# A change to a kernel

A Trainium2 kernel in raw Bass. Each change is traced through the code before it is run; then its result is given, and at the end why.

## The inputs

The reference program's inputs, by name, type and shape:

~~~text
x: float32 [3125, 64]
src: int32 [53125]
dst: int32 [53125]
edge_attr_8: float32 [53125, 8]
L0_gnn_Wq: float32 [64, 64]
L0_gnn_bq: float32 [64]
L0_gnn_Wk: float32 [64, 64]
L0_gnn_bk: float32 [64]
L0_gnn_Wv: float32 [64, 64]
L0_gnn_bv: float32 [64]
L0_gnn_Wo: float32 [64, 64]
L0_gnn_bo: float32 [64]
L1_gnn_W_P_w: float32 [64, 128]
L1_gnn_W_P_b: float32 [128]
L1_gnn_W_pos: float32 [1, 128]
L1_gnn_qT: float32 [2, 128, 128]
L1_gnn_kT: float32 [2, 128, 128]
L1_gnn_vT: float32 [2, 128, 128]
L1_gnn_ln_scale: float32 [2, 128]
L1_gnn_ln_bias: float32 [2, 128]
L1_gnn_inv_w: float32 [128, 64]
L1_gnn_inv_b: float32 [64]
~~~

## The kernel

This version passes the check below. Parts that the changes do not touch are left out, as marked.

~~~python
from contextlib import ExitStack
import concourse.bass as bass
from concourse import mybir
P = 128
N = 3125
E = 53125
D0, H0 = 64, 8
DM, H1 = 128, 4
LAYERS = 2
NB = -(-N // P)
NPAD = NB * P
TG = 4
SLOTS = 4
RING = 10
HI = 32
W0P = 2 + H0
VW0 = D0 + H0
PB = 512 // VW0
BIG = 1.0e38
CB = 4
EC = -(-E // P)
TAIL = E - (EC - 1) * P
EG = 4
NEG = EC // EG
QUAD = 4
NQ = NEG // QUAD
T = 440
NG = T // TG
BC = 8
FAR = -1000
EARLY, BESIDE, BETWEEN = 96, 1, 8
PC = EC // 4
C = -(-NB // CB)
OWN = [(c, range(c * CB, min(c * CB + CB, NB))) for c in range(C)]
FIRST = [OWN[C - 1]] + OWN[:C - 1]
assert NB % CB == 1 and N % P and EC % (EG * QUAD) == 0 and NPAD - N < P
assert T * P + P > E + NB * (P - 1) and T % BC == 0 and BC % TG == 0
assert EC % 4 == 0 and EARLY <= PC and EARLY + NQ * BESIDE + BETWEEN < EC
def build(nc, x, src, dst, edge_attr, wq, bq, wk, bk, wv, bv, wo, bo, wp, wpb, wpos, qT, kT, vT,
          ln_scale, ln_bias, inv_w, inv_b, out):
    f32, i32, f16, bf16 = mybir.dt.float32, mybir.dt.int32, mybir.dt.float16, mybir.dt.bfloat16
    ALU = mybir.AluOpType
    ACT = mybir.ActivationFunctionType
    AX = mybir.AxisListType
    ds = bass.ds
    ctx = ExitStack()
    with ctx:
        def sb(name, shape, dt=f32):
            return ctx.enter_context(nc.sbuf_tensor(name, shape, dt))
        def dram(name, shape, dt=f32):
            return nc.dram_tensor(name, shape, dt, kind="Internal").ap()
        def sem(name):
            return ctx.enter_context(nc.semaphore(name))
        def sems(name, n):
            return [sem(f"{name}{k}") for k in range(n)]
        sorted_d = dram("sorted_d", [P * T, W0P])
        grouped_d = dram("grouped_d", [P * T, 2], i32)
        segT0_d = dram("segT0_d", [T, P], bf16)
        segT1_d = dram("segT1_d", [T, P], bf16)
        kv0_d = dram("kv0_d", [NPAD, 2 * D0])
        kv1_d = [dram(f"kv1_{l}_d", [NPAD, 2 * DM]) for l in range(LAYERS)]
        ident = sb("ident", [P, P])
        ident16 = sb("ident16", [P, P], f16)
        below = sb("below", [P, P])
        above = sb("above", [P, P])
        after = sb("after", [P, P])
# ... lines 67 to 70 left out
        node = sb("node", [P, 1])
        S0 = sb("S0", [P, T, W0P])
        rows0 = sb("rows0", [P, EC], i32)
        gate0 = sb("gate0", [P, T + 1])
        blk_bc = gate0[:, 0:T]
        seg0 = sb("seg0", [P, T])
        tiles = sb("tiles", [P, T], i32)
        blk0, off0, blk1 = tiles[0:1, :], tiles[32:33, :], tiles[64:65, :]
        span0 = sb("span0", [1, HI], i32)
        pay1 = sb("pay1", [P, EC, 2], i32)
        rows1 = sb("rows1", [P, EC], i32)
        S1 = sb("S1", [P, T, 2], i32)
        seg1 = gate0[:, 0:T]
        arena = sb("arena", [P, T * D0 + 256])
        work = sb("work", [P, 5632])
        def taker(tensor, taken):
            at = [taken]
            def take(*shape, dt=f32):
                size = 1
                for n in shape:
                    size *= n
                words = size if dt in (f32, i32) else -(-size // 2)
                ap = tensor[:, at[0]:at[0] + words]
                at[0] += words
                if dt is not f32:
                    ap = ap.bitcast(dt)[:, 0:size]
                if len(shape) == 2:
                    ap = ap.rearrange("p (a b) -> p a b", a=shape[0])
                if len(shape) == 3:
                    ap = ap.rearrange("p (a b c) -> p a b c", a=shape[0], b=shape[1])
                return ap
            return take
        take = taker(arena, 18944)
        src1, dst1 = take(EC, dt=i32), take(EC, dt=i32)
        digit_i = take(EC, dt=i32)
        khi = take(EC, dt=f16)
        klo, keyc = take(EC), take(EC)
        A16 = take(2, EG, HI, dt=f16)
        B16 = take(2, EG, P, dt=f16)
        AT = take(2, EG, P)[0:HI]
# ... lines 111 to 115 left out
        place, ratio, lane, over = (take(QUAD * EG) for _ in range(4))
        lane_i = take(QUAD * EG, dt=i32)
        cnt, incl, seed = take(P)[0:HI], take(P)[0:HI], take(P)[0:HI]
        look = take(4)[0:HI]
        tiles_i = take(2, dt=i32)[0:HI, 0:1]
        tiles_f, ends0 = (take(1)[0:HI] for _ in range(2))
        ge0 = take(T)[0:HI]
# ... lines 123 to 132 left out
        place_f = take(EC)
        blk_i, place1, hi1, lo1 = (take(EC, dt=i32) for _ in range(4))
        blk_f = take(EC, dt=f16)
        tot1, cnt1, end1, base1, ge1 = take(NB), take(NB), take(NB), take(NB), take(T)[0:NB]
        cnt1_i = take(NB, dt=i32)
        sel1, endp1 = take(NB)[0:NB], take(2)[0:NB, 0:1]
        values = arena[:, 0:T * D0].rearrange("p (t c) -> p t c", c=D0)
# ... lines 140 to 146 left out
        hs, sq = take(NB, D0), take(NB, D0)
        more_kv = [take(TG, 2 * DM) for _ in range(RING - SLOTS)]
        diff = work[:, 0:P]
        take = taker(work, 0)
        RT = take(2, TG * P)
# ... lines 152 to 171 left out
        eps = sb("eps", [P, 1])
        kv = sb("kv", [P, SLOTS, TG, 2 * DM])
        ring = [kv[:, n, :, :] for n in range(SLOTS)] + more_kv
        kv_flat = kv[:, :, :, :].rearrange("p a b c -> p (a b c)")
        hT = kv_flat[0:D0 + 2, 0:NPAD]
        fwd = kv_flat[:, 0:(H0 + 1) * (T + 2)].rearrange("p (h t) -> p h t", h=H0 + 1)
        R = sb("R", [P, SLOTS, TG, P])
# ... lines 179 to 184 left out
        CH = NB * H0 // 2
# ... lines 186 to 191 left out
        PS = ctx.enter_context(nc.psum_tensor("PS", [P, 8 * 512], f32))
# ... lines 193 to 237 left out
        s_w = sem("s_w")
        s_zero = sem("s_zero")
        s_var = sem("s_var")
        s_std = sem("s_std")
# ... lines 242 to 302 left out
        s_add = sem("s_add")
        s_kv0 = sems("s_kv0_", SLOTS)
        s_kv1 = sems("s_kv1_", RING)
        s_segb0 = sems("s_segb0_", 4)
        s_segb1 = sems("s_segb1_", 4)
        vcount = [0]
        def vstep(ins):
            vcount[0] += 1
            ins.then_inc(s_v, 1)
            nc.vector.wait_ge(s_v, vcount[0])
        def since(eng, semaphore, value):
            if value > 0:
                eng.wait_ge(semaphore, value)
        H = banks[0][0:HI, 0:P]
        KEYS = [banks[2 + n][:, 0:P] for n in range(2)]
        LOOK = [banks[4 + n][:, 0:P] for n in range(2)]
        ATP = banks[6].bitcast(f16)[0:HI, 0:EG * P].rearrange("p (j e) -> p j e", j=EG)
        MORE = [banks[n][:, 0:QUAD * EG * 3].rearrange("p (c k) -> p c k", k=3) for n in (1, 7)]
        STARTS = banks[7][0:HI, 0:1]
        BLOCKS0 = banks[7][:, 0:T]
        SPAN = banks[6][0:1, 0:HI]
        COUNTS, BEFORE = banks[7][:, 0:NB], banks[7][:, 32:32 + NB]
        BLOCKS1 = banks[7][:, 0:T]
        def loads_sync(sp):
# ... lines 327 to 337 left out
            sp.wait_ge(s_pat, 1)
            sp.dma_start(sorted_d.rearrange("(p t) w -> p t w", p=P), S0[:, :, :]).then_inc(s_fill, 16)
            sp.dma_start(grouped_d.rearrange("(p t) w -> p t w", p=P), S1[:, :, :]).then_inc(s_fill, 16)
        def sorted_sync(sp):
            sp.wait_ge(s_sc0, 16 * EC)
            sp.wait_ge(s_tab0, 16 * C)
            sp.dma_start(S0[:, :, :], sorted_d.rearrange("(p t) w -> p t w", p=P)).then_inc(s_S, 16)
        iota_h = iota16[:, 0:HI].unsqueeze(1).to_broadcast([P, EG, HI])
        def onehots(g, b):
            cols = slice(g * EG, g * EG + EG)
            nc.vector.tensor_tensor(A16[:, b, :, :], iota_h, khi[:, cols].unsqueeze(2).to_broadcast([P, EG, HI]),
                                    ALU.is_equal)
            for j in range(EG):
                done = nc.vector.tensor_scalar(B16[:, b, j, :], iota16[:, :], klo[:, g * EG + j:g * EG + j + 1],
                                               None, ALU.is_equal)
            done.then_inc(s_oh, 1)
        def keys_vector(dve):
            dve.wait_ge(s_ends, 64)
            vstep(nc.vector.tensor_scalar(digit_i, dst1, 7, None, ALU.logical_shift_right))
            vstep(nc.vector.tensor_copy(khi, digit_i))
            vstep(nc.vector.tensor_scalar(digit_i, dst1, P - 1, None, ALU.bitwise_and))
            vstep(nc.vector.tensor_copy(klo, digit_i))
            nc.vector.tensor_scalar(keyc, dst1, -2048.0, None, ALU.add).then_inc(s_key, 1)
            dve.wait_ge(s_key, 1)
            dve.wait_ge(s_fill, 32)
            nc.vector.tensor_scalar(S0[:, 0:EC, 0:1], dst1.unsqueeze(2), 1.0, None, ALU.add)
            nc.vector.tensor_copy(S0[:, 0:EC, 1:2].bitcast(i32), src1.unsqueeze(2)).then_inc(s_pay, 1)
        def sort_vector(dve):
            for g in range(NEG):
# ... lines 367 to 439 left out
        def sort_tensor(pe):
            nc.tensor.matmul(H, zeros16[:, 0:HI], zeros16, start=True, stop=True, skip_group_check=True)
            def count(b, j):
                return nc.tensor.matmul(H, A16[:, b, j, :], B16[:, b, j, :], start=False,
                                        stop=True, skip_group_check=True)
            for g in range(NEG):
# ... lines 446 to 454 left out
            def transposes(g, b):
                pe.wait_ge(s_oh, NEG + g + 1)
                since(pe, s_ats, g)
                for j in range(EG):
                    done = nc.tensor.transpose(ATP[:, j, :], A16[:, b, j, :], ident16[:, :])
                done.then_inc(s_at, 1)
# ... lines 461 to 489 left out
        def payload_scalar(act):
            act.wait_ge(s_attr, 32)
            act.wait_ge(s_fill, 32)
            nc.scalar.copy(S0[:, 0:EC - 1, 2:W0P], attr[:, 0:EC - 1, :])
            nc.scalar.copy(S0[0:TAIL, EC - 1, 2:W0P], attr[0:TAIL, EC - 1, :]).then_inc(s_pay, 1)
            act.wait_ge(s_pay, 1)
        def sort_scalar(act):
            act.wait_ge(s_key, 1)
            def diagonal(c):
                nc.scalar.activation(diag[:, c % (2 * EG), :], ident16[:, :], ACT.Copy,
                                     scale=keyc[:, c:c + 1]).then_inc(s_diag, 1)
            def transposed(g, b):
                act.wait_ge(s_at, g + 1)
                nc.scalar.copy(AT[:, b, :, :], ATP).then_inc(s_ats, 1)
            def table(n, slot):
                act.wait_ge(s_h, n)
                nc.scalar.copy(Hs[:, slot, :], H).then_inc(s_hs, 1)
# ... lines 507 to 522 left out
        def scatter0_gpsimd(gp, q):
            gp.wait_ge(s_row, q + 1)
            for c in range(q * QUAD * EG, (q + 1) * QUAD * EG):
                n = P if c < EC - 1 else TAIL
                gp.indirect_dma_start(
                    out=sorted_d, out_offset=bass.IndirectOffsetOnAxis(ap=rows0[0:n, c:c + 1], axis=0),
                    in_=S0[0:n, c, :], in_offset=None).then_inc(s_sc0, 16)
        def scatter1_gpsimd(gp, columns):
            for t in columns:
                n = P if t < EC - 1 else TAIL
                if t % PC == 0:
                    gp.wait_ge(s_row1, t // PC + 1)
                gp.indirect_dma_start(
                    out=grouped_d, out_offset=bass.IndirectOffsetOnAxis(ap=rows1[0:n, t:t + 1], axis=0),
                    in_=pay1[0:n, t, :], in_offset=None).then_inc(s_sc1, 16)
        def scatters_gpsimd(gp):
            gp.wait_ge(s_fill, 32)
            scatter1_gpsimd(gp, range(EARLY))
            gp.wait_ge(s_pay, 2)
            at = EARLY
            for q in range(NQ):
                scatter0_gpsimd(gp, q)
                scatter1_gpsimd(gp, range(at, at + BESIDE))
                at += BESIDE
            scatter1_gpsimd(gp, range(at, at + BETWEEN))
        def group_vector(dve):
            vstep(nc.vector.tensor_scalar(blk_i, src1, 7, None, ALU.logical_shift_right))
            vstep(nc.vector.tensor_copy(blk_f, blk_i))
            nc.vector.tensor_scalar(pay1[:, :, 0:1], src1.unsqueeze(2), P - 1, None, ALU.bitwise_and)
            nc.vector.tensor_copy(pay1[:, :, 1:2], dst1.unsqueeze(2))
            nc.vector.memset(ones1, 1.0)
            dve.wait_ge(s_tp, C)
            for b in range(NB):
                done = nc.vector.tensor_scalar(A1[:, b, :], blk_f, float(b), None, ALU.is_equal, ALU.add,
                                               accum_out=tot1[:, b:b + 1])
            done.then_inc(s_tot1, 1)
            dve.wait_ge(s_cnt1, 1)
            vstep(nc.vector.tensor_scalar(cnt1_i, COUNTS, float(P - 1), None, ALU.add))
            vstep(nc.vector.tensor_scalar(cnt1_i, cnt1_i, 7, None, ALU.logical_shift_right))
            vstep(nc.vector.tensor_copy(cnt1, cnt1_i))
            vstep(nc.vector.tensor_tensor_scan(end1, ones[:, 0:NB], cnt1, 0.0, ALU.mult, ALU.add))
            vstep(nc.vector.tensor_tensor(base1, end1, cnt1, ALU.subtract))
            vstep(nc.vector.scalar_tensor_tensor(base1, base1, float(P), BEFORE, ALU.mult, ALU.add))
            vstep(nc.vector.tensor_scalar(base1, base1, -1.0, None, ALU.add))
            vstep(nc.vector.scalar_tensor_tensor(sel1, end1[0:NB, :], 1.0, ident[0:NB, 0:NB], ALU.mult,
                                                 ALU.mult, accum_out=endp1))
            nc.vector.tensor_scalar(ge1, iota_t[0:NB, :], endp1, None, ALU.is_ge).then_inc(s_ge1, 1)
            for n in range(2 * NB + 1):
                group_step(dve, 0, n)
            dve.wait_ge(s_blk1, 1)
            vstep(nc.vector.tensor_scalar(blk1, BLOCKS1[64:65, :], float(NB - 1), None, ALU.min))
        def group_step(dve, k, n):
            cols = slice(k * PC, (k + 1) * PC)
            if n < NB:
                if n == 0:
                    since(dve, s_row1, k)
                    if k == 0:
                        dve.wait_ge(s_tot1, 1)
                nc.vector.tensor_tensor_scan(M1[:, n, :], ones1[:, cols], A1[:, n, cols], base1[:, n:n + 1],
                                             ALU.mult, ALU.add).then_inc(s_scan1, 1)
            elif n < 2 * NB:
                b = n - NB
                if b == 0:
                    dve.wait_ge(s_scan1, (k + 1) * NB)
                    vstep(nc.vector.tensor_copy(base1, M1[:, :, PC - 1]))
                nc.vector.tensor_tensor(M1[:, b, :], M1[:, b, :], A1[:, b, cols], ALU.mult).then_inc(s_place1, 1)
            else:
                dve.wait_ge(s_place1, (k + 1) * NB)
                vstep(nc.vector.tensor_reduce(place_f[:, cols], M1.rearrange("p b t -> p t b"), AX.X, ALU.add))
                vstep(nc.vector.tensor_copy(place1[:, cols], place_f[:, cols]))
                vstep(nc.vector.tensor_scalar(hi1[:, cols], place1[:, cols], 7, None, ALU.logical_shift_right))
                vstep(nc.vector.tensor_scalar(lo1[:, cols], place1[:, cols], P - 1, None, ALU.bitwise_and))
                nc.vector.scalar_tensor_tensor(rows1[:, cols], lo1[:, cols], float(T), hi1[:, cols], ALU.mult,
                                               ALU.add).then_inc(s_row1, 1)
        def group_tensor(pe):
            pe.wait_ge(s_tot1, 1)
            nc.tensor.matmul(COUNTS, ones[:, :], tot1, start=True, stop=True)
            nc.tensor.matmul(BEFORE, above[:, :], tot1, start=True, stop=True).then_inc(s_cnt1, 1)
            pe.wait_ge(s_ge1, 1)
            nc.tensor.matmul(BLOCKS1, ones[0:NB, :], ge1, start=True, stop=True).then_inc(s_blk1, 1)
        s_g = sem("s_g")
        gcount = [0]
        def gstep(ins):
            gcount[0] += 1
            ins.then_inc(s_g, 1)
            nc.gpsimd.wait_ge(s_g, gcount[0])
        def constants_gpsimd(gp):
            kw = dict(allow_small_or_imprecise_dtypes=True)
            nc.gpsimd.memset(src1[:, EC - 1:EC], NPAD)
            nc.gpsimd.memset(dst1[:, EC - 1:EC], NPAD).then_inc(s_tail, 1)
            nc.gpsimd.memset(xs[:, NB - 1:NB, :], 0.0).then_inc(s_zero, 1)
            nc.gpsimd.iota(diff, [[1, P]], base=0, channel_multiplier=-1, **kw)
            nc.gpsimd.iota(iota[:, :], [[1, P]], base=0, channel_multiplier=0, **kw)
            nc.gpsimd.iota(iota16[:, :], [[1, P]], base=0, channel_multiplier=0, **kw)
            nc.gpsimd.iota(iota_t, [[1, T]], base=0, channel_multiplier=0, **kw).then_inc(s_const, 1)
            nc.gpsimd.memset(eps[:, :], 1e-6).then_inc(s_zero, 1)
            nc.gpsimd.memset(S1[:, :, 0:1], FAR)
            nc.gpsimd.memset(S1[:, :, 1:2], 0)
            gstep(nc.gpsimd.memset(S0[:, :, :], 0.0))
            nc.gpsimd.memset(S0[:, :, 0:1], float(FAR)).then_inc(s_pat, 1)
        def constants_vector(dve):
            nc.vector.memset(ones[:, :], 1.0)
            nc.vector.memset(ones16[:, :], 1.0)
            nc.vector.memset(zeros16, 0.0)
            dve.wait_ge(s_const, 1)
            nc.vector.tensor_scalar(ident[:, :], diff, 0.0, None, ALU.is_equal)
            nc.vector.tensor_scalar(ident16[:, :], diff, 0.0, None, ALU.is_equal)
            nc.vector.tensor_scalar(below[:, :], diff, 0.0, None, ALU.is_lt)
            nc.vector.tensor_scalar(after[:, :], diff, 1.0, None, ALU.is_equal)
            nc.vector.tensor_scalar(node[:, :], diff[:, 0:1], -1.0, None, ALU.mult)
            nc.vector.tensor_scalar(above[:, :], diff, 0.0, None, ALU.is_gt).then_inc(s_mask, 1)
            dve.wait_ge(s_mask, 1)
        def load_weights(sp):
            def w(dst_ap, src_ap):
                sp.dma_start(dst_ap, src_ap).then_inc(s_w, 16)
                wcount[0] += 16
            rowv = lambda a: a.rearrange("(o n) -> o n", o=1)
            col = lambda a: a.rearrange("(n o) -> n o", o=1)
            for n, (m, v) in enumerate(((wq, bq), (wk, bk), (wv, bv))):
                w(W0[0:D0, n * D0:(n + 1) * D0], m)
                w(W0[D0:D0 + 1, n * D0:(n + 1) * D0], rowv(v))
            w(Wo[0:D0, :], wo)
            w(Wo[D0:D0 + 1, :], rowv(bo))
            w(Wp[0:D0, :], wp)
            w(Wp[D0:D0 + 1, :], rowv(wpb))
            w(Wp[D0 + 1:D0 + 2, :], wpos)
            for l in range(LAYERS):
                for n, m in enumerate((qT, kT, vT)):
                    w(W1[:, l, n, :], m[l])
                w(lns[:, l:l + 1], col(ln_scale[l]))
                w(lnb[:, l:l + 1], col(ln_bias[l]))
            w(lns_bc[:, :], ln_scale[0].partition_broadcast(P))
            w(lnb_bc[:, :], ln_bias[0].partition_broadcast(P))
            w(invw[:, :], inv_w)
            w(invb[:, :], inv_b.partition_broadcast(P))
        wcount = [0]
        def load_x(sp):
            sp.wait_ge(s_zero, 1)
            full = (NB - 1) * P
            sp.dma_start(xs[:, 0:NB - 1, :], x[0:full].rearrange("(b p) c -> p b c", p=P)).then_inc(s_x, 16)
            sp.dma_start(xs[0:N - full, NB - 1, :], x[full:N]).then_inc(s_x, 16)
        def norm_vector(dve, n, dev_h, dev_sq):
            if n == 0:
                vstep(nc.vector.memset(hT[D0:D0 + 2, :], 1.0))
            vstep(nc.vector.tensor_reduce(mean[:, :], xs[:, :, :], AX.X, ALU.add))
            vstep(nc.vector.tensor_scalar(mean[:, :], mean[:, :], 1.0 / D0, None, ALU.mult))
            vstep(nc.vector.tensor_tensor(dev_h, xs[:, :, :],
                                          mean[:, :].unsqueeze(2).to_broadcast([P, NB, D0]), ALU.subtract))
            vstep(nc.vector.tensor_tensor(dev_sq, dev_h, dev_h, ALU.mult))
            vstep(nc.vector.tensor_reduce(var[:, :], dev_sq, AX.X, ALU.add))
            nc.vector.tensor_scalar(var[:, :], var[:, :], 1.0 / D0, 1e-5, ALU.mult, ALU.add).then_inc(s_var, 1)
            dve.wait_ge(s_std, n + 1)
            vstep(nc.vector.reciprocal(var[:, :], var[:, :]))
            vstep(nc.vector.tensor_tensor(dev_h, dev_h,
                                          var[:, :].unsqueeze(2).to_broadcast([P, NB, D0]), ALU.mult))
            nc.vector.tensor_scalar(dev_h, dev_h, 0.0, None, ALU.max).then_inc(s_hn, 1)
        def norm_scalar(act, n):
            act.wait_ge(s_var, n + 1)
            nc.scalar.activation(var[:, :], var[:, :], ACT.Sqrt).then_inc(s_std, 1)
        def turned_scalar(act, n):
            for c, own in OWN:
                act.wait_ge(s_tp, n * C + c + 1)
                nc.scalar.copy(hT[0:D0, c * CB * P:(own[-1] + 1) * P],
                               banks[c][0:D0, 0:len(own) * P]).then_inc(s_ts, 1)
        def turned_tensor(pe, n, rows_h):
            pe.wait_ge(s_hn, n + 1)
            for c, own in OWN:
                for b in own:
                    done = nc.tensor.transpose(banks[c][0:D0, (b % CB) * P:(b % CB + 1) * P], rows_h[:, b, :],
                                               ident[:, :])
                done.then_inc(s_tp, 1)
            pe.wait_ge(s_ts, (n + 1) * C)
        def project0_tensor(pe):
            pe.wait_ge(s_w, wcount[0])
            for b in range(NB):
                since(pe, s_pjs, b - 3)
                nc.tensor.matmul(banks[b % 4][:, 0:3 * D0], hT[0:D0 + 1, b * P:(b + 1) * P], W0[:, :], start=True,
                                 stop=True).then_inc(s_pj, 1)
        def project0_scalar(act):
            for b in range(NB):
                act.wait_ge(s_pj, b + 1)
                nc.scalar.copy(q0[:, b, :], banks[b % 4][:, 0:D0])
                nc.scalar.copy(kvst[:, b, :], banks[b % 4][:, D0:3 * D0]).then_inc(s_pjs, 1)
        def tables0_sync(sp):
            for c, own in OWN:
                sp.wait_ge(s_pjs, own[-1] + 1)
                sp.dma_start(kv0_d[own[0] * P:(own[-1] + 1) * P].rearrange("(b p) c -> p b c", p=P),
                             kvst[:, own[0]:own[-1] + 1, :]).then_inc(s_tab0, 16)
        def gather0_gpsimd(gp):
            gp.wait_ge(s_tab0, 16 * C)
            gp.wait_ge(s_S, 16)
            for g in range(NG):
                since(gp, s_prod0, g - SLOTS + 1)
                since(gp, s_vc, g - SLOTS + 1)
                for j in range(TG):
                    t = g * TG + j
                    gp.indirect_dma_start(
                        out=kv[:, g % SLOTS, j, 0:2 * D0], out_offset=None, in_=kv0_d,
                        in_offset=bass.IndirectOffsetOnAxis(ap=S0[:, t, 1:2].bitcast(i32), axis=0)
                    ).then_inc(s_kv0[g % SLOTS], 16)
        def seg0_vector(dve):
            dve.wait_ge(s_S, 16)
            nodes = S0[:, :, 0:1].rearrange("p t w -> p (t w)")
            nc.vector.tensor_tensor(seg0[:, :], nodes, blk_bc, ALU.subtract).then_inc(s_seg0, 1)
            dve.wait_ge(s_seg0, 1)
            vstep(nc.vector.tensor_tensor(gate0[:, 1:T], nodes[:, 1:T], nodes[:, 0:T - 1], ALU.is_equal))
            nc.vector.memset(gate0[:, 0:1], -BIG)
            nc.vector.memset(gate0[:, T:T + 1], -BIG)
            nc.vector.tensor_scalar(gate0[:, 1:T], gate0[:, 1:T], 2 * BIG, -BIG, ALU.mult, ALU.add).then_inc(s_gate, 1)
            dve.wait_ge(s_t0, 1)
            nc.vector.tensor_copy(segT, banks[7][0:T // 4, :].rearrange("p (a e) -> p a e", a=4)).then_inc(s_t0s, 1)
        def seg_tensor(pe, seg, ready, turned):
            pe.wait_ge(ready, 1)
            n = T // 4
            for a in range(4):
                done = nc.tensor.transpose(banks[7][0:n, a * P:(a + 1) * P], seg[:, a * n:(a + 1) * n],
                                           ident[:, :])
            done.then_inc(turned, 1)
        def seg0_sync(sp):
            sp.wait_ge(s_t0s, 1)
            sp.dma_start(segT0_d.rearrange("(a p) e -> p a e", a=4), segT).then_inc(s_t0d, 16)
            sp.wait_ge(s_t0d, 16)
        def spread0_sync(sp):
            for u in range(T // BC):
                since(sp, s_RT0, (u - 3) * (BC // TG))
                sp.dma_start(segb[:, u % 4, :], segT0_d[u * BC:(u + 1) * BC, :].rearrange("t e -> (t e)")
                             .partition_broadcast(P)).then_inc(s_segb0[u % 4], 16)
        def a_vector(dve):
            def one_hot_t(g):
                u = g // (BC // TG)
                dve.wait_ge(s_segb0[u % 4], 16 * (u // 4 + 1))
                since(dve, s_qe0, g - 1)
                at = (g % (BC // TG)) * TG * P
                nc.vector.tensor_scalar(RT[:, g % 2, :], segb[:, u % 4, at:at + TG * P], node[:, 0:1], None,
                                        ALU.is_equal).then_inc(s_RT0, 1)
            one_hot_t(0)
            dve.wait_ge(s_span, 1)
            load_spans()
            for g in range(NG):
                if g + 1 < NG:
                    one_hot_t(g + 1)
                dve.wait_ge(s_kv0[g % SLOTS], 16 * TG * (g // SLOTS + 1))
                dve.wait_ge(s_qe0, g + 1)
                since(dve, s_red0, g - 1)
                nc.vector.tensor_tensor(prod[:, g % 2, :, 0:D0], kv[:, g % SLOTS, :, 0:D0],
                                        banks[g % 2][:, 0:TG * D0].rearrange("p (j c) -> p j c", j=TG),
                                        ALU.mult).then_inc(s_prod0, 1)
                dve.wait_ge(s_prod0, g + 1)
                since(dve, s_lg0, g - 1)
                nc.vector.tensor_reduce(red[:, g % 2, :].rearrange("p (j h) -> p j h", j=TG),
                                        prod[:, g % 2, :, 0:D0].rearrange("p j (h d) -> p j h d", h=H0),
                                        AX.X, ALU.add).then_inc(s_red0, 1)
                dve.wait_ge(s_red0, g + 1)
                at = S0[:, g * TG:(g + 1) * TG, 2:W0P]
                nc.vector.scalar_tensor_tensor(
                    at, red[:, g % 2, :].rearrange("p (j h) -> p j h", j=TG), (D0 // H0) ** -0.5, at,
                    ALU.mult, ALU.add).then_inc(s_lg0, 1)
        def load_tensor(table, g, most):
            _, got = nc.values_load_multi_w_load_instructions(
                table[:, g * TG:(g + 1) * TG], min_val=0, max_val=most, engines=[mybir.EngineType.PE])
            return got
        def a_tensor(pe):
            table = q0[:, :, :].rearrange("p b c -> p (b c)")
            for g in range(NG):
                blocks = load_tensor(blk0, g, NB - 1)
                pe.wait_ge(s_RT0, g + 1)
                since(pe, s_prod0, g - 1)
                for j in range(TG):
                    done = nc.tensor.matmul(banks[g % 2][:, j * D0:(j + 1) * D0], RT[:, g % 2, j * P:(j + 1) * P],
                                            table[:, ds(blocks[j] * D0, D0)], start=True, stop=True)
                done.then_inc(s_qe0, 1)
        def a_scalar(act):
            for g in range(NG):
                act.wait_ge(s_kv0[g % SLOTS], 16 * TG * (g // SLOTS + 1))
                nc.scalar.copy(values[:, g * TG:(g + 1) * TG, :], kv[:, g % SLOTS, :, D0:2 * D0]).then_inc(s_vc, 1)
        LGT = S0[:, :, 2:W0P].rearrange("p t h -> p h t")
        places0 = []
        def load_spans():
            _, got = nc.values_load_multi_w_load_instructions(
                span0[0:1, 0:NB + 1], min_val=0, max_val=T, engines=[mybir.EngineType.DVE])
            places0.extend(got)
        def runs(source_f, source_b):
            for h in range(H0):
                nc.vector.tensor_tensor_scan(fwd[:, h, 1:T + 1], gate0[:, 0:T], source_f[:, h, :], -BIG, ALU.min,
                                             ALU.max)
                done = nc.vector.tensor_tensor_scan(bwd[:, h, T:0:-1], gate0[:, T:0:-1], source_b[:, h, ::-1], -BIG,
                                                    ALU.min, ALU.max)
            vstep(done)
        def max_vector(dve):
# ... lines 812 to 816 left out
            done.then_inc(s_clear0, 1)
            nodes = S0[:, :, 0:1].rearrange("p t w -> p w t")
            for line in (fwd, bwd):
                nc.vector.tensor_copy(line[:, H0:H0 + 1, 1:T + 1], nodes)
# ... lines 821 to 868 left out
            def turn(bank, pair):
                for n, rows_h in enumerate(pair):
                    flat = rows_h[:, 0:H0, :].rearrange("p h b -> p (h b)")
                    for k in range(2):
                        done = nc.tensor.transpose(bank[0:CH, (n * 2 + k) * P:(n * 2 + k + 1) * P],
                                                   flat[:, k * CH:(k + 1) * CH], ident[:, :])
                return done
# ... lines 876 to 884 left out
        def max_scalar(act):
            for n in range(2):
                act.wait_ge(s_turn, n + 1)
                nc.scalar.copy(lines[:, 2 * n:2 * n + 2, :, :],
                               banks[(7, 4)[n]][0:CH, :].rearrange("p (k a e) -> p k a e", k=2, a=2)
                               ).then_inc(s_lines, 1)
            act.wait_ge(s_shift, 1)
            at = S0[:, :, 2:W0P]
            nc.scalar.activation(at, at, ACT.Exp).then_inc(s_ex, 1)
            act.wait_ge(s_ex, 1)
        def b_vector(dve):
            dve.wait_ge(s_ex, 1)
            for g in range(NG):
                since(dve, s_sum0, g - SLOTS + 1)
                for j in range(TG):
                    t = g * TG + j
                    done = nc.vector.tensor_scalar(R[:, g % SLOTS, j, :], iota[:, :], seg0[:, t:t + 1], None,
                                                   ALU.is_equal)
                done.then_inc(s_R0, 1)
                since(dve, s_sum0, g - 1)
                nc.vector.tensor_tensor(
                    vw0[:, g % 2, :, 0:D0].rearrange("p j (h d) -> p j h d", h=H0),
                    values[:, g * TG:(g + 1) * TG, :].rearrange("p j (h d) -> p j h d", h=H0),
                    S0[:, g * TG:(g + 1) * TG, 2:W0P].unsqueeze(3).to_broadcast([P, TG, H0, D0 // H0]),
                    ALU.mult).then_inc(s_vw0, 1)
        def b_scalar(act):
            for g in range(NG):
                since(act, s_sum0, g - 1)
                nc.scalar.copy(vw0[:, g % 2, :, D0:VW0], S0[:, g * TG:(g + 1) * TG, 2:W0P]).then_inc(s_wb, 1)
        def b_tensor(pe):
            pe.wait_ge(s_clear0, 1)
            for g in range(NG):
                places = load_tensor(off0, g, 4 * 512 - VW0)
                pe.wait_ge(s_R0, g + 1)
                pe.wait_ge(s_vw0, g + 1)
                pe.wait_ge(s_wb, g + 1)
                for j in range(TG):
                    done = nc.tensor.matmul(PS[:, ds(places[j], VW0)], R[:, g % SLOTS, j, :], vw0[:, g % 2, j, :],
                                            start=False, stop=True, skip_group_check=True)
                done.then_inc(s_sum0, 1)
        PARTS = [(banks[n][:, 0:(min(n * PB + PB, NB) - n * PB) * VW0].rearrange("p (b c) -> p b c", c=VW0),
# ... lines 926 to 946 left out
        def out_tensor(pe):
            for g in range(4):
                for b in range(g * 7, min(g * 7 + 7, NB)):
                    done = nc.tensor.matmul(banks[g][:, (b % 7) * D0:(b % 7 + 1) * D0],
                                            hT[0:D0 + 1, b * P:(b + 1) * P], Wo[:, :], start=True, stop=True)
                done.then_inc(s_o, 1)
        def seg1_vector(dve):
            dve.wait_ge(s_S1, 16)
            nc.vector.tensor_copy(seg1, S1[:, :, 0:1].rearrange("p t w -> p (t w)")).then_inc(s_seg1, 1)
            dve.wait_ge(s_t1, 1)
            nc.vector.tensor_copy(segT, banks[7][0:T // 4, :].rearrange("p (a e) -> p a e", a=4)).then_inc(s_t1s, 1)
        def seg1_sync(sp):
            sp.wait_ge(s_sc1, 16 * EC)
            sp.dma_start(S1[:, :, :], grouped_d.rearrange("(p t) w -> p t w", p=P)).then_inc(s_S1, 16)
            sp.wait_ge(s_t1s, 1)
            sp.dma_start(segT1_d.rearrange("(a p) e -> p a e", a=4), segT).then_inc(s_t1d, 16)
            sp.wait_ge(s_t1d, 16)
        def spread1_sync(sp, l, parts):
            for u in parts:
                n = u + l * (T // BC)
                if n >= 4:
                    sp.wait_ge(s_RT1, (n - 3) * (BC // TG))
                sp.dma_start(segb[:, n % 4, :], segT1_d[u * BC:(u + 1) * BC, :].rearrange("t e -> (t e)")
                             .partition_broadcast(P)).then_inc(s_segb1[n % 4], 16)
        def tables1_sync(sp, l):
            ready = l * NB
            for c, own in (FIRST if l else OWN):
                ready += len(own)
                sp.wait_ge(s_qkv, ready)
                sp.dma_start(kv1_d[l][own[0] * P:(own[-1] + 1) * P].rearrange("(b p) c -> p b c", p=P),
                             qkv[:, own[0]:own[-1] + 1, DM:3 * DM]).then_inc(s_tab1, 16)
        def embed_tensor(pe):
            for c, own in OWN:
                w = len(own) * P
                lo = c * CB * P
                since(pe, s_eTs, c - 1)
                nc.tensor.matmul(banks[c % 2][:, 0:w], Wp[:, :], hT[:, lo:lo + w], start=True,
                                 stop=True).then_inc(s_eT, 1)
                since(pe, s_en, c - 1)
                for b in own:
                    done = nc.tensor.matmul(banks[2 + c % 2][:, (b % CB) * DM:(b % CB + 1) * DM],
                                            hT[:, b * P:(b + 1) * P], Wp[:, :], start=True, stop=True)
                done.then_inc(s_emb, 1)
                project1_tensor(pe, 0, c, own)
        def project1_tensor(pe, l, c, own):
            pe.wait_ge(s_eTs, l * C + c + 1)
            for b in own:
                n = l * NB + b
                since(pe, s_qkv, n - 1)
                nc.tensor.matmul(banks[6 + n % 2][:, 0:3 * DM],
                                 embT[:, c % 2, (b % CB) * P:(b % CB + 1) * P],
                                 W1[:, l, :, :].rearrange("p a n -> p (a n)"), start=True,
                                 stop=True).then_inc(s_pq, 1)
        def project1_scalar(act, l, c, own):
            for b in own:
                n = l * NB + b
                act.wait_ge(s_pq, n + 1)
                nc.scalar.copy(qkv[:, b, :], banks[6 + n % 2][:, 0:3 * DM]).then_inc(s_qkv, 1)
        def embed_scalar(act):
            for c, own in OWN:
                w = len(own) * P
                act.wait_ge(s_eT, c + 1)
                if c >= 2:
                    act.wait_ge(s_pq, OWN[c - 2][1][-1] + 1)
                nc.scalar.copy(embT[:, c % 2, 0:w], banks[c % 2][:, 0:w]).then_inc(s_eTs, 1)
                project1_scalar(act, 0, c, own)
        def embed_vector(dve):
            for c, own in OWN:
                dve.wait_ge(s_emb, c + 1)
                nc.vector.tensor_copy(emb[:, own[0]:own[-1] + 1, :],
                                      banks[2 + c % 2][:, 0:len(own) * DM].rearrange("p (b c) -> p b c", c=DM)
                                      ).then_inc(s_en, 1)
        NUM = PS[:, 0:NB * DM].rearrange("p (b c) -> p b c", c=DM)
        rden1 = rden[:, :, :].rearrange("p b h -> p (b h)")[:, 0:NB * H1]
        rden1_h = rden1.rearrange("p (b h) -> p b h", h=H1)
        DEN = PS[:, NB * DM:NB * (DM + H1)]
        def clear_vector(dve, l):
            dve.wait_ge(s_qkv, (l + 1) * NB)
            for n in range(7):
                done = nc.vector.memset(banks[n], 0.0)
            done.then_inc(s_clear, 1)
        def gather1_gpsimd(gp, l):
            if l == 0:
                gp.wait_ge(s_S1, 16)
            gp.wait_ge(s_tab1, 16 * C * (l + 1))
            for g in range(NG):
                n = l * NG + g
                s = n % RING
                since(gp, s_vw1, n - RING + 1)
                for j in range(TG):
                    t = g * TG + j
                    gp.indirect_dma_start(
                        out=ring[s][:, j, :], out_offset=None, in_=kv1_d[l],
                        in_offset=bass.IndirectOffsetOnAxis(ap=S1[:, t, 1:2], axis=0)).then_inc(s_kv1[s], 16)
        def c_vector(dve, l):
            def one_hot_t(g):
                n = l * NG + g
                if g % (BC // TG) == 0:
                    u = n // (BC // TG)
                    dve.wait_ge(s_segb1[u % 4], 16 * (u // 4 + 1))
                since(dve, s_qe1, n - 1)
                at = (g % (BC // TG)) * TG * P
                nc.vector.tensor_scalar(RT[:, g % 2, :], segb[:, (n // (BC // TG)) % 4, at:at + TG * P],
                                        node[:, 0:1], None, ALU.is_equal).then_inc(s_RT1, 1)
            def logits(g):
                n = l * NG + g
                s = n % RING
                dve.wait_ge(s_kv1[s], 16 * TG * (n // RING + 1))
                dve.wait_ge(s_qe1, n + 1)
                nc.vector.tensor_tensor(prod[:, g % 2, :, :], ring[s][:, :, 0:DM],
                                        banks[7].rearrange("p (j c) -> p j c", j=TG),
                                        ALU.mult).then_inc(s_prod1, 1)
                dve.wait_ge(s_prod1, n + 1)
                since(dve, s_exp1, n - 1)
                nc.vector.tensor_reduce(red[:, g % 2, 0:TG * H1].rearrange("p (j h) -> p j h", j=TG),
                                        prod[:, g % 2, :, :].rearrange("p j (h d) -> p j h d", h=H1),
                                        AX.X, ALU.add).then_inc(s_red1, 1)
                dve.wait_ge(s_red1, n + 1)
                nc.vector.tensor_scalar(red[:, g % 2, 0:TG * H1], red[:, g % 2, 0:TG * H1], -10.0, 10.0,
                                        ALU.max, ALU.min).then_inc(s_clip1, 1)
            def weigh(g):
                n = l * NG + g
                s = n % RING
                dve.wait_ge(s_exp1, n + 1)
                since(dve, s_sum1, n - 2)
                nc.vector.tensor_tensor(
                    vw[:, n % 3, :, :].rearrange("p j (h d) -> p j h d", h=H1),
                    ring[s][:, :, DM:2 * DM].rearrange("p j (h d) -> p j h d", h=H1),
                    wts[:, n % 3, :, :].unsqueeze(3).to_broadcast([P, TG, H1, DM // H1]),
                    ALU.mult).then_inc(s_vw1, 1)
            one_hot_t(0)
            for g in range(NG):
                if g + 1 < NG:
                    one_hot_t(g + 1)
                logits(g)
                if g > 0:
                    weigh(g - 1)
            weigh(NG - 1)
        def c_scalar(act, l):
            def one_hot(g):
                n = l * NG + g
                s = n % SLOTS
                since(act, s_sum1, n - SLOTS + 1)
                for j in range(TG):
                    t = g * TG + j
                    done = nc.scalar.activation(R[:, s, j, :], iota[:, :], ACT.Abs, scale=-1.0,
                                                bias=seg1[:, t:t + 1])
                done.then_inc(s_dist1, 1)
                act.wait_ge(s_dist1, n + 1)
                nc.scalar.activation(R[:, s, :, :], R[:, s, :, :], ACT.Relu, scale=-1.0,
                                     bias=ones[:, 0:1]).then_inc(s_R1, 1)
            if l == 0:
                act.wait_ge(s_seg1, 1)
            one_hot(0)
            for g in range(NG):
                n = l * NG + g
                if g + 1 < NG:
                    one_hot(g + 1)
                act.wait_ge(s_clip1, n + 1)
                since(act, s_sum1, n - 2)
                nc.scalar.activation(wts[:, n % 3, :, :].rearrange("p j h -> p (j h)"),
                                     red[:, g % 2, 0:TG * H1], ACT.Exp).then_inc(s_exp1, 1)
        def c_tensor(pe, l):
            blocks = [None] * 3
            def load(g):
                _, blocks[g % 3] = nc.values_load_multi_w_load_instructions(
                    blk1[:, g * TG:(g + 1) * TG], min_val=0, max_val=NB - 1,
                    engines=[mybir.EngineType.PE])
            def expand(g):
                n = l * NG + g
                pe.wait_ge(s_RT1, n + 1)
                since(pe, s_prod1, n)
                table = qkv.rearrange("p b c -> p (b c)")
                for j in range(TG):
                    done = nc.tensor.matmul(banks[7][:, j * DM:(j + 1) * DM], RT[:, g % 2, j * P:(j + 1) * P],
                                            table[:, ds(blocks[g % 3][j] * (3 * DM), DM)], start=True, stop=True)
                done.then_inc(s_qe1, 1)
            def sums(g):
                n = l * NG + g
                s = n % SLOTS
                pe.wait_ge(s_R1, n + 1)
                pe.wait_ge(s_vw1, n + 1)
                for j in range(TG):
                    nc.tensor.matmul(PS[:, ds(blocks[g % 3][j] * DM, DM)], R[:, s, j, :], vw[:, n % 3, j, :],
                                     start=False, stop=True, skip_group_check=True)
                    done = nc.tensor.matmul(PS[:, ds(blocks[g % 3][j] * H1 + NB * DM, H1)], R[:, s, j, :],
                                            wts[:, n % 3, j, :], start=False, stop=True, skip_group_check=True)
                done.then_inc(s_sum1, 1)
            pe.wait_ge(s_clear, l + 1)
# ... lines 1136 to 1163 left out
            def norm(i, c, own):
                lo, hi = own[0], own[-1] + 1
                dve.wait_ge(s_std1, l * C + i + 1)
                vstep(nc.vector.reciprocal(var[:, lo:hi], var[:, lo:hi]))
                nc.vector.tensor_tensor(res[:, lo:hi, :], res[:, lo:hi, :],
                                        var[:, lo:hi].unsqueeze(2).to_broadcast([P, hi - lo, DM]),
                                        ALU.mult).then_inc(s_y, 1)
            def output(i, c, own):
                lo, hi = own[0], own[-1] + 1
                dve.wait_ge(s_fin, i + 1)
                nc.vector.tensor_tensor(xs[:, lo:hi, :], xs[:, lo:hi, :],
                                        banks[6 + i % 2][:, 0:(hi - lo) * D0].rearrange("p (b c) -> p b c", c=D0),
                                        ALU.add).then_inc(s_add, 1)
# ... lines 1177 to 1193 left out
            def std(i, c, own):
                lo, hi = own[0], own[-1] + 1
                act.wait_ge(s_var1, l * C + i + 1)
                nc.scalar.activation(var[:, lo:hi], var[:, lo:hi], ACT.Sqrt, scale=1.0 / DM,
                                     bias=eps[:, 0:1]).then_inc(s_std1, 1)
# ... lines 1199 to 1247 left out
        def _(sp):
# ... lines 1249 to 1267 left out
            sp.wait_ge(s_out, 16 * C)
        @block.gpsimd
        def _(gp):
            constants_gpsimd(gp)
            scatters_gpsimd(gp)
            gather0_gpsimd(gp)
            scatter1_gpsimd(gp, range(EARLY + NQ * BESIDE + BETWEEN, EC))
            for l in range(LAYERS):
                gather1_gpsimd(gp, l)
# ... lines 1277 to 1319 left out
        def _(pe):
            pe.wait_ge(s_mask, 1)
            pe.wait_ge(s_zero, 2)
            turned_tensor(pe, 0, hs_early)
            project0_tensor(pe)
# ... lines 1325 to 1340 left out
_INS = ['x', 'src', 'dst', 'edge_attr_8', 'L0_gnn_Wq', 'L0_gnn_bq', 'L0_gnn_Wk', 'L0_gnn_bk', 'L0_gnn_Wv',
# ... lines 1342 to 1344 left out
def kernel(**inputs):
# ... lines 1346 to 1348 left out
    from concourse.bass_utils import run_bass_kernel_spmd as _run
    nc = _bacc.Bacc("TRN2", target_bir_lowering=False, num_devices=1)
    arrays, args = {}, []
    for name in _INS:
        a = _np.ascontiguousarray(inputs[name])
        arrays[f"in_{name}_dram"] = a
        args.append(nc.dram_tensor(f"in_{name}_dram", a.shape, _mybir.dt.from_np(a.dtype), kind="ExternalInput").ap())
    args.append(nc.dram_tensor("out_0_dram", (N, D0), _mybir.dt.from_np(_np.dtype("float32")),
                               kind="ExternalOutput").ap())
    build(nc, *args)
    r = _run(nc, [arrays], core_ids=[0])
    return r.results[0]["out_0_dram"]
~~~

## The check

Each version is built for the chip and then run in the instruction-level simulator with its race detector on. The run must end, and the outputs must be finite and agree with the reference within bounds. A version can fail by a data race, a semaphore race, a deadlock, NaN or inf, wrong values, a read of memory that it has not written, or a refusal by the build. The simulator fills memory that was never written with NaN and refuses most reads of bytes that still belong to an earlier tile. The race detector takes semaphore waits and drains, with what follows from them, as order. Queue order serves between TensorE's matmuls and transposes, except in the row-tile case below; on another engine it does not order a compute instruction's write after an earlier compute instruction's read, whatever the distance. It also counts as data races, when nothing orders them, two engines on one PSUM bank and 32-partition quadrant, reads included; two matmuls from different row tiles of one tiling mode into one bank and quadrant; and two Pool instructions in which different Q7 cores both read or both write the same 16 partitions, the cores being counted from each operand's start partition. A wait on an engine's compute instruction covers its earlier compute instructions. Most reads of SBUF or PSUM bytes last written under another tensor's name are refused, padding included.

## Change 1, to the kernel above

~~~diff
--- before.py
+++ after.py
@@ -617,8 +617,9 @@
             nc.gpsimd.iota(iota_t, [[1, T]], base=0, channel_multiplier=0, **kw).then_inc(s_const, 1)
             nc.gpsimd.memset(eps[:, :], 1e-6).then_inc(s_zero, 1)
             nc.gpsimd.memset(S1[:, :, 0:1], FAR)
-            nc.gpsimd.memset(S1[:, :, 1:2], 0)
+            nc.gpsimd.memset(S1[:, :, 1:2], NPAD)
             gstep(nc.gpsimd.memset(S0[:, :, :], 0.0))
+            nc.gpsimd.memset(S0[:, :, 1:2].bitcast(i32), NPAD)
             nc.gpsimd.memset(S0[:, :, 0:1], float(FAR)).then_inc(s_pat, 1)
         def constants_vector(dve):
             nc.vector.memset(ones[:, :], 1.0)
@@ -718,8 +719,8 @@
                     t = g * TG + j
                     gp.indirect_dma_start(
                         out=kv[:, g % SLOTS, j, 0:2 * D0], out_offset=None, in_=kv0_d,
-                        in_offset=bass.IndirectOffsetOnAxis(ap=S0[:, t, 1:2].bitcast(i32), axis=0)
-                    ).then_inc(s_kv0[g % SLOTS], 16)
+                        in_offset=bass.IndirectOffsetOnAxis(ap=S0[:, t, 1:2].bitcast(i32), axis=0),
+                        bounds_check=NPAD - 1, oob_is_err=False).then_inc(s_kv0[g % SLOTS], 16)
         def seg0_vector(dve):
             dve.wait_ge(s_S, 16)
             nodes = S0[:, :, 0:1].rearrange("p t w -> p (t w)")
@@ -1037,7 +1038,8 @@
                     t = g * TG + j
                     gp.indirect_dma_start(
                         out=ring[s][:, j, :], out_offset=None, in_=kv1_d[l],
-                        in_offset=bass.IndirectOffsetOnAxis(ap=S1[:, t, 1:2], axis=0)).then_inc(s_kv1[s], 16)
+                        in_offset=bass.IndirectOffsetOnAxis(ap=S1[:, t, 1:2], axis=0),
+                        bounds_check=NPAD - 1, oob_is_err=False).then_inc(s_kv1[s], 16)
         def c_vector(dve, l):
             def one_hot_t(g):
                 n = l * NG + g
~~~

### Trace

1. Hunks in order.
 - constants_gpsimd: the S1 column 1 fill goes from 0 to NPAD = 3200, and a new Pool memset puts int 3200 into S0 column 1.
 - gather0_gpsimd: `bounds_check=NPAD - 1, oob_is_err=False`. Touches kv slots, S0, s_kv0.
 - gather1_gpsimd: the same two arguments. Touches ring slots, S1, s_kv1.

2. New memset on Pool. Its neighbours are `gstep(nc.gpsimd.memset(S0[:, :, :], 0.0))`, which waits on s_g, and the column 0 memset with `.then_inc(s_pat, 1)`. The whole-S0 write has therefore completed before column 1 is written. Columns 0 and 1 are disjoint, and all operands start at partition 0, so each Q7 core keeps its own partitions. The s_pat wait covers the earlier Pool instruction. The int32 view of a 4-byte column is SBUF, aligned, and like `S0[:, 0:EC, 1:2].bitcast(i32)` elsewhere. Closed.

3. Where does 3200 travel? loads_sync waits s_pat, then stores S0 and S1 to sorted_d and grouped_d. Vector and Scalar wait `s_fill, 32` before rewriting S0. Scatters overwrite the 53125 real rows; P*T = 56320, so 3195 rows keep FAR and 3200. In the last edge column only TAIL = 53125 - 415*128 = 5 lanes are scattered. Real indices are at most 3124, below 3199, so only pads exceed the bound.

4. Semaphore counts: could a skipped row lose an increment? The increment belongs to the DMA, four per group, and a_vector waits 16*4*(g//4+1). A skipped row drops its data, not the DMA's completion. The Trainium skill says all 16 engines post for SWDGE; it does not discuss rows dropped for bounds. Nothing printed ties the count to rows.

5. What do pad lanes now hold? The earlier bytes of the slot. In gather0, slots 0..3 are first used by tiles 0..15. kv then holds only hT data on partitions 0..65 from the printed lines, so partitions 66..127 may still be NaN. Question: is there a pad in tiles 0..15? `rows1 = lo*T + hi`, with S viewed as (p t), puts place & 127 on the partition and place >> 7 on the tile; the layer 0 sort appears to do the same. Pads fill the end of each block's last tile. Block 0 has 128 nodes averaging 17 edges, about 2176; 16 tiles hold 2048. Pads then first appear at tile 16 or 17, group 4, slot 0, already filled in group 0. This depends on the edges: a block 0 below 2048 would expose NaN, about 2.7 deviations away for uniform draws.

6. Stale but finite K and V in layer 0. segT for pads is negative, so RT is zero in that column and the expanded q is 0; prod = K*0 = 0, the same logit as before. V is stale and finite; `R` compares iota with seg0 (FAR minus block), giving zero, so the sum gets 0. Middle groups, and fully empty tiles near 439, reuse old rows likewise. Closed for finite contents.

7. gather1: ring slots 0..3 take tiles 0..15, full for a block of about 2176. Slots 4..9 take tiles 16..39 and lie in more_kv in the arena. Pads at tiles 16/17 and about 34 meet the first use of these slots. Who wrote those bytes? a_scalar writes `values[:, g*TG:(g+1)*TG, :]` for every lane, arena words 0..28159, finite including pads by step 6. Later arena tensors (hs, sq and others) hold finite numbers too. Only the last 256 words lie outside values; if more_kv reaches there, that is slot 9's tile 39, inside block 2 and full. The exact offset is in left-out lines.

8. Layer 1 arithmetic on pads: S1 column 0 is FAR, so RT is 0, prod 0, clip 0, exp 1, vw = stale V. `ACT.Relu, scale=-1.0, bias=ones` of a distance near 1000 gives R = 0. Contribution 0. At l = 1 the slots hold earlier ring rows, also finite.

9. Ordering of stale reads: the bytes were written before the gather that waits s_vw1, s_prod0, s_vc or s_tab1, and the consumer waits that gather's semaphore. Name: kv and arena are each one tensor, so old bytes carry the right name.

10. Weighing: the riskiest access is the first read of slots 4..9's pad lanes. `values[...]` having filled the arena closes it, and the about 2176 edges of block 0 close slots 0..3. The remaining risk is NaN from a thin first block or an unwritten tail, which would come out as E. A pass is forecast.

Verdict before the run: it passes the check (chance of passing: 66 in 100).

### Result

The version produced NaN or inf.

~~~text
NonfiniteError: kv has 1600 nan elements, 4.8828125%
~~~

## Trying a fix

Step 5 found it: a thin block 0 leaves a pad in a slot's first use. The message's 4.8828125% makes 32768 elements, P * TG * D0, one layer 0 half of a kv slot; 1600 elements are 25 skipped lanes of D0. The gathered bytes need a finite value first.

~~~diff
--- before.py
+++ after.py
@@ -713,4 +713,5 @@
             gp.wait_ge(s_tab0, 16 * C)
             gp.wait_ge(s_S, 16)
+            gstep(nc.gpsimd.memset(kv[:, :, :, 0:2 * D0], 0.0))
             for g in range(NG):
                 since(gp, s_prod0, g - SLOTS + 1)
@@ -1031,4 +1032,8 @@
                 gp.wait_ge(s_S1, 16)
             gp.wait_ge(s_tab1, 16 * C * (l + 1))
+            if l == 0:
+                for slot in ring:
+                    done = nc.gpsimd.memset(slot, 0.0)
+                gstep(done)
             for g in range(NG):
                 n = l * NG + g
~~~

Each memset covers only bytes that the following gathers write, behind the same s_tab0, s_S, s_S1 and s_tab1 waits, so hT and the arena should be free there. gstep orders the zeros before the first DMA. The second memset closes the same slip in layer 1, and in the last 256 arena words if `more_kv` reaches there. The remaining risk is a left-out user of those bytes whose order the gathers obtained only through a later path, which seems small. Chance of passing: 87 in 100.

The patched version passed the check.

The pass confirms that the skipped lanes lacked a finite value, and zeros before first use cure that; the patched version was not run on a chip. "Thin block 0" is not shown: it rests on left-out sort lines, and `gate0` speaks for pads in nearly every tile. The layer 1 fill was not tested alone, and its reach to "the last 256 arena words" guesses at left-out offsets. The first gather of `gather0_gpsimd`, and that of `gather1_gpsimd` at l = 0, now waits for a fill; at l = 1 there is none.

## Why change 1 failed

The rule comes from the check: the simulator fills memory that was never written with NaN, so a lane that a gather skips, and that is read into the arithmetic afterwards as here, needs a finite value from an earlier write. Before the change each pad index was 0, the gather fetched row 0, and every lane was written.

On first use, slots 0 to 3 are unwritten except under `hT` (partitions 0 to 65, words 0 to 3199 of 4096), as far as the printed lines show.

Pads likely reach the early tiles without a thin block 0, because layer 0 runs lie along tiles within a partition, as `gate0` and `runs` indicate; the lines that compute `rows0` are left out. Likely, block 0 has 18 tiles and 2181 edges. Its 123 pads are then six full lanes plus one from tile 3 on, which gives group 0 its 6·4+1 = 25. Which of the two reads failed, K or V, is not printed.

On a chip the leftover SBUF bytes decide: NaN or inf times zero spoils sums, other bytes do nothing. Not run.

The trace in hindsight. Step 5 named the danger, NaN in a slot's first use, but tied it to the wrong condition. "Pads fill the end of each block's last tile", with "the layer 0 sort appears to do the same", carried layer 1's `rows1` arithmetic over to layer 0 unchecked. The printed code speaks against it: `nodes[:, 1:T], nodes[:, 0:T - 1], ALU.is_equal` compares neighbouring tiles on one partition, and `runs` scans along T, so a node's edges run along tiles within a lane. The names `ratio`, `lane` and `STARTS` fit that. Pads then likely sit in the last lanes of nearly every tile of a block, tiles 0 to 15 included, without a thin block 0.

Step 5 also noted that partitions 66 to 127 may be NaN, which was right, but missed that `hT` ends at word 3200, leaving slot 3's j = 1 to 3 unwritten on all partitions. Step 6's condition "finite contents" fails, and so does step 7's inference that pads are finite "by step 6". Step 9's "the bytes were written before the gather" is false for the same lanes: on first use no printed line had written them. Step 10 rests on these.

Step 7's unwritten arena tail was not shown to be a fault: the patched version fills every ring slot before layer 1's gathers, so its pass does not tell whether that was needed.

To carry over. When a gather starts skipping out-of-range rows, find who wrote each skipped lane before the slot's first use. Derive where the pads lie from that layer's own code rather than from another layer's index formula.
